# Token mixing, state-space convolution and an eight-expert top-two routed feed-forward layer

A Trainium2 kernel in raw Bass, and a series of changes to it. Each change is traced through the code, then its result is given.

The kernel runs its phases in turn: token mixing, a Hankel-matrix state convolution, the router, the experts and the combination. The router phase walks `NG` = 32 groups of four sequences. In it the tensor engine computes two 1024-wide layers from high and low halves, the Scalar engine applies `relus`, the Vector engine splits each result into halves, and Pool and the Vector engine share the low half of `w2`. The router's buffers reuse space: on the left some of them lie over `y_left`, which SP stores in five slices counted by `left_stored`, and on the right `a2_hi`, `a2_lo` and `w3` lie over the raw copy of `w2`. Order between engines in this phase comes from semaphores such as `hi_done`, `w2_ready`, `relu_done` and `lo_ready`, and from `left_gone`, which waits for the stored slices.

## The inputs

The reference program's inputs, by name, type and shape:

~~~text
x: float32 [128, 125, 256]
L0_tok_Wv: float32 [256, 256]
L0_tok_bv: float32 [256]
L0_tok_Wo: float32 [256, 256]
L0_tok_bo: float32 [256]
L0_tok_decay_w: float32 [32]
L0_attn_log_dt: float32 [256]
L0_attn_log_A_real: float32 [256, 32]
L0_attn_A_imag: float32 [256, 32]
L0_attn_C: float32 [256, 32, 2]
L0_attn_D: float32 [256]
L0_ffn_rW1: float32 [256, 1024]
L0_ffn_rb1: float32 [1024]
L0_ffn_rW2: float32 [1024, 1024]
L0_ffn_rb2: float32 [1024]
L0_ffn_rW3: float32 [1024, 8]
L0_ffn_rb3: float32 [8]
L0_ffn_eW1: float32 [8, 256, 1024]
L0_ffn_eb1: float32 [8, 1024]
L0_ffn_eW2: float32 [8, 1024, 256]
L0_ffn_eb2: float32 [8, 256]
~~~

## The kernel

This version passes the check below. Parts that the changes do not touch are left out, as marked.

~~~python
from contextlib import ExitStack
import concourse.bass as bass
from concourse import mybir
F32 = mybir.dt.float32
F32R = mybir.dt.float32r
BF16 = mybir.dt.bfloat16
I32 = mybir.dt.int32
ALU = mybir.AluOpType
ACT = mybir.ActivationFunctionType
AX = mybir.AxisListType.X
P = 128
B, TIN, C = 128, 125, 256
T = TIN + 1
TAPS = 32
NM = 32
CC = C // P
HID = 1024
HC = HID // P
E = 8
CAP = int(T / E * 1.25)
SL = E * CAP
HSL = SL // 2
EPS = 1e-5
GB = 4
NG = B // GB
GT = GB * T
PAIRS = B // 2
STEP = 4
TURNS = PAIRS // STEP
LPAD = 256
HANKEL = 64
HANKEL_SLOTS = 8
# ... lines 33 to 35 left out
ROUND = 12582912.0
TWO_PI = 6.283185307179586
# ... lines 38 to 40 left out
PI_BELOW = 3.1415925
def wait(eng, sem, value):
    if isinstance(value, int) and value <= 0:
        return
    eng.wait_ge(sem, value)
# ... lines 46 to 81 left out
RSTD_STEPS = 2 + 3 * 3
# ... lines 83 to 86 left out
def phase_tokens(nc, A, scratch, xn, hankel):
    h1_dram, kern_dram, taps_dram = scratch["h1"], scratch["kern"], scratch["taps"]
    with ExitStack() as ctx:
        def sb(name, shape, dt=F32):
            return ctx.enter_context(nc.sbuf_tensor(name, shape, dt))
        def sem(name):
            return ctx.enter_context(nc.semaphore(name))
# ... lines 94 to 107 left out
        PART = 32
# ... lines 109 to 124 left out
        def far(name, shape, dt=F32):
            return far_space.enter_context(nc.sbuf_tensor(name, shape, dt, side="right"))
# ... lines 127 to 137 left out
        NA, NB = 8, 16
# ... lines 139 to 145 left out
        AH = NA // 4
# ... lines 147 to 150 left out
        hankel["rows"] = hankel["space"].enter_context(nc.sbuf_tensor("rows_in", [T, HANKEL, P], F32, side="right"))
        ps_s = [ctx.enter_context(nc.psum_tensor(f"ps_s{n}", [P, 512], F32)) for n in range(STEP)]
        ps_h = [ctx.enter_context(nc.psum_tensor(f"ps_h{n}", [P, 512], F32)) for n in range(STEP)]
# ... lines 154 to 200 left out
            def turn(i, load=True, store=True):
                if load:
                    for k in range(STEP):
                        wait(sp, conv_done, i * STEP + k + 1)
                        load_x(sp, (i + 1) * STEP + k, k)
                if store:
                    for k in range(STEP):
                        v = (i - 1) * STEP + k
                        wait(sp, h1_ready, v + 1)
                        sp.dma_start(h1_dram[:, bass.ds(2 * v, 2), :], h1[:, bass.ds(2 * v, 2), :])\
                          .then_inc(h1_stored[k], 16)
# ... lines 212 to 324 left out
            def turn(i, conv=True, proj=True, norm=True):
                if conv:
                    for k in range(STEP):
                        u = i * STEP + k
                        act.wait_ge(conv_done, u + 1)
                        wait(act, proj_done, u - STEP + 1)
                        act.activation(s_hi[:, k], ps_s[k][:, 0:2 * CC * T], ACT.Copy).then_inc(s_hi_ready, 1)
                for k in range(STEP + 1):
                    if norm and k < STEP:
                        wait_apart(act, h1_stored[k], 16 * (i - 1), passed_act)
                    if proj and k < STEP:
                        v = (i - 1) * STEP + k
                        wait_apart(act, proj_done, v + 1, passed_act)
                        act.copy(h1[:, bass.ds(2 * v, 2), :], ps_h[k][0:T, :].rearrange("p (b c) -> p b c", b=2))\
                           .then_inc(h1_ready, 1)
                    if norm and k > 0:
                        normalise(i - 2, k - 1)
# ... lines 342 to 351 left out
        def _(dve):
# ... lines 353 to 371 left out
            for j in range(2):
                low = slice(PART, 2 * PART)
                ins = dve.tensor_tensor(bias[low, j], ps_b[low, 0:C], bias[low, j].bitcast(F32), ALU.subtract)
            ins.then_inc(weights_ready, 1)
            m = {n: x[:].rearrange("p c n -> p (c n)") for n, x in g.items()}
# ... lines 377 to 394 left out
            def modes():
# ... lines 396 to 409 left out
                ch.step(dve.tensor_tensor(m["t"], m["zi"], m["ii"], ALU.mult))
                ch.step(dve.tensor_tensor(m["den"], m["den"], m["t"], ALU.subtract))
                ch.step(dve.tensor_tensor(m["u"], m["mag"], m["ii"], ALU.mult))
                ch.step(dve.tensor_tensor(m["t"], m["zi"], m["ir"], ALU.mult))
# ... lines 414 to 417 left out
                ch.step(dve.tensor_tensor(m["t"], m["u"], c_im, ALU.mult))
                ch.step(dve.tensor_tensor(m["cr"], m["cr"], m["t"], ALU.subtract))
                ch.step(dve.tensor_scalar(m["cr"], m["cr"], 2.0, None, ALU.mult))
                ch.step(dve.tensor_tensor(m["ci"], m["den"], c_im, ALU.mult))
# ... lines 422 to 424 left out
            def turn(i, conv=True, proj=True):
                if conv:
                    for k in range(STEP):
                        u = i * STEP + k
                        dve.wait_ge(s_hi_ready, u + 1)
                        dve.tensor_tensor(s_lo[:, k], ps_s[k][:, 0:2 * CC * T], s_hi[:, k].bitcast(F32),
                                          ALU.subtract).then_inc(s_lo_ready, 1)
                if proj:
                    for k in range(STEP):
# ... lines 434 to 456 left out
        def _(pe):
# ... lines 458 to 473 left out
            def turn(i, conv_=True, proj=True):
# ... lines 475 to 485 left out
                if proj:
                    for k in range(STEP):
# ... lines 488 to 491 left out
                        for j in range(2):
                            for c in range(CC):
                                n = (j * CC + c) * T
                                last = matmul3(pe, ps_h[k][0:T, j * C:(j + 1) * C], s_hi[:, k, n:n + T],
                                               s_lo[:, k, n:n + T], w_hi[:, c, :], w_lo[:, c, :], False,
                                               j == 1 and c == CC - 1)
                        last.then_inc(proj_done, 1)
            turn(0, proj=False)
# ... lines 500 to 503 left out
def phase_states(nc, A, scratch, xn, hankel, raw1):
    CH = 4
    UNITS = 16
    BANKS = 8
    TURNS_B = C // (CH * UNITS)
    LD = 2
    SLOTS = UNITS // LD
    assert UNITS * CH == HANKEL and SLOTS == HANKEL_SLOTS
    y_dram, rows_in, toep_loaded = scratch["y"], hankel["rows"], hankel["loaded"]
    with ExitStack() as ctx:
        toep = ctx.enter_context(nc.sbuf_tensor("toep", [T, UNITS * CH, T], F32))
        ps = [ctx.enter_context(nc.psum_tensor(f"ps_y{n}", [P, CH, P], F32)) for n in range(BANKS)]
        toep_ready = ctx.enter_context(nc.semaphore("toep_ready"))
        y_done = ctx.enter_context(nc.semaphore("y_done"))
        y_ready = ctx.enter_context(nc.semaphore("y_ready"))
        y_stored = ctx.enter_context(nc.semaphore("y_stored"))
        raw_in = ctx.enter_context(nc.semaphore("raw_in"))
        passed_dve = ctx.enter_context(nc.semaphore("b_passed_dve"))
# ... lines 522 to 524 left out
            def turn(i):
                for s in range(SLOTS):
                    wait(sp, toep_ready, (i - 1) * SLOTS + s + 1)
                    load_hankel(sp, scratch, hankel, i, s)
# ... lines 529 to 534 left out
        def _(dve):
            def turn(i):
                for s in range(SLOTS):
                    dve.wait_ge(toep_loaded[s], 16 * (i + 1))
                    wait_apart(dve, y_done, (i - 1) * UNITS + (s + 1) * LD, passed_dve)
                    h = slice(s * LD * CH, (s + 1) * LD * CH)
                    dve.tensor_copy(toep[:, h, :], rows_in[:, h, T - 1::-1]).then_inc(toep_ready, 1)
            turn(0)
# ... lines 543 to 546 left out
            def turn(i):
                for n in range(UNITS):
                    if n % LD == 0:
                        pe.wait_ge(toep_ready, i * SLOTS + n // LD + 1)
                    wait(pe, y_ready, i * UNITS + n - BANKS + 1)
                    for c in range(CH):
                        h = (i * UNITS + n) * CH + c
                        last = pe.matmul(ps[n % BANKS][0:T, c, :], toep[:, n * CH + c, :], xn[:, :, bass.ds(h, 1)].rearrange("p b o -> p (b o)"),
                                         start=True, stop=True)
                    last.then_inc(y_done, 1)
# ... lines 557 to 560 left out
        def _(act):
            def turn(i):
                for n in range(UNITS):
                    h = (i * UNITS + n) * CH
                    act.wait_ge(y_done, i * UNITS + n + 1)
                    act.copy(xn[:, :, bass.ds(h, CH)], ps[n % BANKS][0:T].rearrange("p h b -> p b h")).then_inc(y_ready, 1)
# ... lines 567 to 570 left out
            for n in range(4):
                b = slice(n * B // 4, (n + 1) * B // 4)
                act.dma_start(y_dram[:, b, 0:P], xn[:, b, 0:P]).then_inc(y_stored, 16)
            with act.Fori(TURNS_B // 2, TURNS_B) as i:
                turn(i)
def phase_router(nc, A, scratch, w, raw, y_left, place, gate):
    h1_dram, y_dram, h2_dram, rows_dram = scratch["h1"], scratch["y"], scratch["h2"], scratch["rows"]
    NT = HC
    RELU = 4
    MM = 4
    with ExitStack() as ctx:
        def sb(name, shape, dt=F32, side="left"):
            return ctx.enter_context(nc.sbuf_tensor(name, shape, dt, side=side))
        def sem(name):
            return ctx.enter_context(nc.semaphore(name))
# ... lines 586 to 594 left out
        logit = sb("logit", [T, GB, E])
        ex = sb("ex", [T, GB, E])
        prob = sb("prob", [T, GB, E])
        key = sb("key", [T, GB, E])
        first = sb("first", [T, GB, E])
        rest = sb("rest", [T, GB, E])
        chosen = sb("chosen", [T, GB, E])
        chosen_bf = sb("chosen_bf", [T, GB * E], BF16)
        m1 = sb("m1", [T, GB])
        m2 = sb("m2", [T, GB])
        w["w1_hi"] = sb("w1_hi", [P, CC, HID], F32R)
        w["w1_lo"] = sb("w1_lo", [P, CC, HID], F32R)
        w["rb1"], w["rb2"], w["rb3"] = sb("rb1", [P, HC]), sb("rb2", [P, HC]), sb("rb3", [P, E])
        raw3 = sb("raw3", [P, HC, E])
        h1 = sb("c_h1", [T, GB, C])
        y = sb("c_y", [T, GB, C])
        h2 = sb("c_h2", [T, GB, C])
        x2 = sb("c_x2", [T, GB, C])
        stats = sb("c_stats", [T, GB, 6])
        mv = sb("c_mv", [T, GB, 2])
        var = sb("c_var", [T, GB])
        rstd = sb("c_rstd", [T, GB])
        newton = sb("c_newton", [T, GB])
        shift = sb("c_shift", [T, GB])
        xT_hi = sb("xT_hi", [P, CC, GT], F32R)
        xT_lo = sb("xT_lo", [P, CC, GT], F32R)
        a2_hi = sb("a2_hi", [P, HC, GT], F32R, side="right")
        a2_lo = sb("a2_lo", [P, HC, GT], F32R, side="right")
        w["w3"] = sb("w3", [P, HC, 2 * E], F32R, side="right")
        relu = sb("relu", [P, RELU, GT], side="right")
        ps_m = [ctx.enter_context(nc.psum_tensor(f"ps_m{n}", [P, 512], F32)) for n in range(MM)]
        ps_x = [ctx.enter_context(nc.psum_tensor(f"ps_x{n}", [P, 512], F32)) for n in range(3)]
        ps_l = ps_x[2]
        ps_r = ctx.enter_context(nc.psum_tensor("ps_r", [P, 512], F32))
        logit_ps = ps_r[0:T, 0:GB * 2 * E].rearrange("p (b e) -> p b e", b=GB)
        pos_ps = ps_r[0:T, GB * 2 * E:GB * 3 * E]
        h1_in = sem("c_h1_in")
        y_in = sem("c_y_in")
        h2_ready = sem("c_h2_ready")
        h2_stored = sem("c_h2_stored")
        stats_done = sem("c_stats_done")
# ... lines 636 to 662 left out
        rows_stored = sem("rows_stored")
        passed_dve = sem("c_passed_dve")
        passed_pe = sem("c_passed_pe")
        small_in = sem("small_in")
        raw2_in = [sem(f"raw2_in{k}") for k in range(HC)]
        hi_done = sem("router_hi_done")
        w1_ready = sem("w1_ready")
        w2_ready = sem("w2_ready")
        w3_ready = sem("w3_ready")
        made = sem("router_consts")
        consts_ready = sem("router_consts_ready")
        block = ctx.enter_context(nc.Block())
        LEFT = [slice(0, 16), slice(112, B), slice(16, 48), slice(48, 80), slice(80, 112)]
        left_stored = [sem(f"left_stored{n}") for n in range(len(LEFT))]
        def left_gone(eng, upto):
            for n in range(upto + 1):
                eng.wait_ge(left_stored[n], 16)
        TILES = 2 * NT
        ROUTE_STEPS = 19
        PIECES = GB * CC
        def bank_of(piece):
            n = piece % 3 * SL
            return ps_x[piece // 3][:, n:n + SL]
        def w2_low(eng, k):
            eng.wait_ge(hi_done, k + 2)
            eng.tensor_tensor(w["w2_lo"][:, k], raw["w2"][:, k], w["w2_hi"][:, k].bitcast(F32), ALU.subtract)\
               .then_inc(w2_ready, 1)
        def groups(eng, turn, before, after):
            before()
# ... lines 692 to 698 left out
        def _(sp):
# ... lines 700 to 710 left out
            def store_left(n):
                sp.dma_start(y_dram[:, LEFT[n], P:C], y_left[:, LEFT[n], P:C]).then_inc(left_stored[n], 16)
            sp.dma_start(h1[:], h1_dram[:, 0:GB, :]).then_inc(h1_in, 16)
            store_left(0)
            store_left(1)
            sp.wait_ge(left_stored[0], 16)
            sp.dma_start(y[:], y_dram[:, 0:GB, :]).then_inc(y_in, 16)
            sp.dma_start(raw3[:], A["L0_ffn_rW3"].rearrange("(k p) n -> p k n", p=P)).then_inc(small_in, 16)
            for name, dst in (("L0_ffn_rb1", w["rb1"]), ("L0_ffn_rb2", w["rb2"])):
                sp.dma_start(dst[:], A[name].rearrange("(k p) -> p k", p=P),
                             allow_slow_non_contiguous=True).then_inc(small_in, 16)
            sp.dma_start(w["rb3"][:], bass.AP(A["L0_ffn_rb3"].tensor, 0, [[0, P], [1, E]])).then_inc(small_in, 16)
            for n in range(2, len(LEFT)):
                store_left(n)
            for k in range(HC):
                sp.dma_start(raw["w2"][:, k], A["L0_ffn_rW2"][k * P:(k + 1) * P]).then_inc(raw2_in[k], 16)
            left_gone(sp, len(LEFT) - 1)
            store_h2(0)
            load(1)
            store_h2(1)
            load(2)
            def turn(g):
                store_rows(g - 1)
                store_h2(g + 1)
                load(g + 2)
# ... lines 736 to 745 left out
        def _(pool):
            left_gone(pool, 0)
            pool.memset(w["ident"][:], 0.0).then_inc(made, 1)
            pool.memset(w["earlier"][:], 1.0).then_inc(made, 1)
            pool.wait_ge(made, 1)
            pool.affine_select(out=w["ident"][:], in_=w["ident"][:], compare_op=ALU.not_equal, fill=1.0, base=0,
                               pattern=[[-1, P]], channel_multiplier=1).then_inc(consts_ready, 1)
            pool.wait_ge(made, 2)
            pool.affine_select(out=w["earlier"][:], in_=w["earlier"][:], compare_op=ALU.is_gt, fill=0.0, base=0,
                               pattern=[[1, T]], channel_multiplier=-1).then_inc(consts_ready, 1)
            pool.iota(w["rank"][:], pattern=[[0, GB], [-1, E]], base=E, channel_multiplier=0,
                      allow_small_or_imprecise_dtypes=True).then_inc(consts_ready, 1)
            pool.iota(w["slot_no"][:], pattern=[[0, GB * E], [1, CAP]], base=0, channel_multiplier=0,
                      allow_small_or_imprecise_dtypes=True).then_inc(consts_ready, 1)
            left_gone(pool, 4)
            for k in range(0, 6, 2):
                w2_low(pool, k)
        @block.scalar
        def _(act):
            def norm(g):
                wait(act, norm_ready, g + 1)
                wait(act, rest_ready, g)
                wait(act, xT_done, g)
                for b in range(GB):
                    act.activation(x2[:, b], h2[:, b], ACT.Identity, bias=shift[:, b:b + 1], scale=rstd[:, b:b + 1])\
                       .then_inc(norm_done, 1)
            def copy_xT(g):
                wait(act, xT_done, g + 1)
                for c in range(CC):
                    act.copy(xT_hi[:, c], ps_x[c][:, 0:GT]).then_inc(xT_hi_ready, 1)
            def relus(g, layer, tiles):
                bias = w["rb1"] if layer == 0 else w["rb2"]
                for t in tiles:
                    n = g * TILES + layer * NT + t
                    act.wait_ge(tile_done, n + 1)
                    wait(act, lo_ready, n - RELU + 1)
                    act.activation(relu[:, t % RELU], ps_m[t % MM][:, 0:GT], ACT.Relu,
                                   bias=bias[:, t:t + 1]).then_inc(relu_done, 1)
            def copy_logT(g):
                wait(act, logT_done, g + 1)
                act.copy(logT[:], ps_l[0:2 * E, 0:GT]).then_inc(logT_copied, 1)
            def exps(g):
                wait(act, exp_ready, g + 1)
                act.activation(ex[:], logit[:], ACT.Exp).then_inc(exp_done, 1)
# ... lines 790 to 795 left out
            def part0(g):
                wait(act, rows_done, g)
                wait(act, norm_done, GB * (g + 1))
                act.copy(x2_part[0][:], x2[:]).then_inc(part0_ready, 1)
            def part1(g):
                wait(act, rest_ready, g + 1)
                act.copy(x2_part[1][:], x2_rest[:]).then_inc(part1_ready, 1)
            def turn(g, route=True, prep=True):
                if route:
                    relus(g, 0, range(NT))
                    copy_logT(g - 1)
                else:
                    relus(g, 0, range(4))
                    left_gone(act, 3)
                    w2_high(range(2))
                    relus(g, 0, [4, 5])
                    w2_high([2, 3])
                    relus(g, 0, [6, 7])
                    w2_high(range(4, HC))
                    act.wait_ge(w2_ready, HC)
                    act.copy(w["w3"][:, :, 0:E], raw3[:]).then_inc(hi_done, 1)
                    left_gone(act, 4)
                relus(g, 1, [0])
                if route:
                    exps(g - 1)
                relus(g, 1, [1, 2, 3])
                if route:
                    copy_rows(g - 1)
                part0(g)
                relus(g, 1, [4])
                if prep:
                    norm(g + 1)
                part1(g)
                relus(g, 1, [5])
                if prep:
                    copy_xT(g + 1)
                relus(g, 1, [6, 7])
            def w2_high(chunks):
                for k in chunks:
                    act.wait_ge(raw2_in[k], 16)
                    act.copy(w["w2_hi"][:, k], raw["w2"][:, k]).then_inc(hi_done, 1)
            def before():
                left_gone(act, 1)
                act.copy(w["w1_hi"][:], raw["w1"][:]).then_inc(hi_done, 1)
                norm(0)
                copy_xT(0)
                act.wait_ge(small_in, 64)
                act.wait_ge(w1_ready, 1)
            def after():
                copy_logT(NG - 1)
                exps(NG - 1)
                copy_rows(NG - 1)
            groups(act, turn, before, after)
        @block.vector
        def _(dve):
# ... lines 851 to 867 left out
            def split_xT(g):
                wait(dve, xT_hi_ready, CC * (g + 1))
                for c in range(CC):
                    dve.tensor_tensor(xT_lo[:, c], ps_x[c][:, 0:GT], xT_hi[:, c].bitcast(F32), ALU.subtract)\
                       .then_inc(xT_ready, 1)
            def splits(g, layer, tiles):
                hi, lo = (a1_hi, a1_lo) if layer == 0 else (a2_hi, a2_lo)
                for t in tiles:
                    n = g * TILES + layer * NT + t
                    dve.wait_ge(relu_done, n + 1)
                    if layer == 1 and t == 0:
                        wait(dve, logT_done, g)
                    dve.tensor_copy(hi[:, t], relu[:, t % RELU]).then_inc(hi_ready, 1)
                    dve.wait_ge(hi_ready, n + 1)
                    dve.tensor_tensor(lo[:, t], relu[:, t % RELU], hi[:, t].bitcast(F32), ALU.subtract)\
                       .then_inc(lo_ready, 1)
            def rest_of_x2(g):
                wait(dve, part0_ready, g + 1)
                wait(dve, part2_ready, g)
                dve.tensor_tensor(x2_rest[:], x2[:], x2_part[0][:], ALU.subtract).then_inc(rest_ready, 1)
            def part2(g):
                wait(dve, part1_ready, g + 1)
                dve.tensor_tensor(x2_part[2][:], x2_rest[:], x2_part[1][:], ALU.subtract).then_inc(part2_ready, 1)
            def over_e(x):
                return x[:].rearrange("p (b o) -> p b o", o=1).to_broadcast((T, GB, E))
# ... lines 893 to 898 left out
            def choose(g):
                ch = Chain(dve, route_chain, g * ROUTE_STEPS)
                wait(dve, logit_done, g + 1)
                bias = w["rb3"][0:T, :].rearrange("p (o e) -> p o e", o=1).to_broadcast((T, GB, E))
                ch.step(dve.tensor_tensor(logit[:], logit_ps[:, :, 0:E], bias, ALU.add))
                ch.step(dve.tensor_tensor(logit[:], logit_ps[:, :, E:2 * E], logit[:], ALU.add))
                ch.step(dve.tensor_reduce(m1[:], logit[:], AX, ALU.max))
                dve.tensor_tensor(logit[:], logit[:], over_e(m1), ALU.subtract).then_inc(exp_ready, 1)
                wait(dve, exp_done, g + 1)
                ch.step(dve.reduce_sum(m2[:], ex[:], AX))
                ch.step(dve.reciprocal(m1[:], m2[:]))
                ch.step(dve.tensor_tensor(prob[:], ex[:], over_e(m1), ALU.mult))
                best(ch, prob[:], first[:])
                ch.step(dve.scalar_tensor_tensor(rest[:], first[:], -2.0, prob[:], ALU.mult, ALU.add))
                best(ch, rest[:], chosen[:])
                ch.step(dve.tensor_tensor(chosen[:], chosen[:], first[:], ALU.add))
                dve.tensor_copy(chosen_bf[:], chosen[:].rearrange("p b e -> p (b e)")).then_inc(chosen_ready, 1)
                dve.tensor_tensor(gate[:, bass.ds(g * GB * E, GB * E)].rearrange("p (b e) -> p b e", b=GB),
                                  prob[:], chosen[:], ALU.mult)
                assert ch.n == ROUTE_STEPS - 1
            def slots(g):
                at = place[:, bass.ds(g * GB * E, GB * E)]
                wait(dve, pos_done, g + 1)
                dve.tensor_scalar(key[:], chosen[:], -1000.0, 1000.0, ALU.mult, ALU.add).then_inc(route_chain, 1)
                dve.wait_ge(route_chain, (g + 1) * ROUTE_STEPS)
                dve.tensor_tensor(at, pos_ps, key[:].rearrange("p b e -> p (b e)"), ALU.add)\
                   .then_inc(place_ready, 1)
                wait(dve, place_ready, g + 1)
                wait(dve, rows_done, g)
                dve.tensor_tensor(onehot[:], w["slot_no"][0:T],
                                  at.rearrange("p (n o) -> p n o", o=1).to_broadcast((T, GB * E, CAP)),
                                  ALU.is_equal).then_inc(onehot_ready, 1)
            def turn(g, route=True, prep=True):
                if not route:
                    left_gone(dve, 2)
                splits(g, 0, range(NT))
                if not route:
                    left_gone(dve, 4)
                    for k in (1, 3, 5, 6, 7):
                        w2_low(dve, k)
                    dve.wait_ge(w2_ready, HC)
                    dve.wait_ge(hi_done, HC + 2)
                    dve.tensor_tensor(w["w3"][:, :, E:2 * E], raw3[:], w["w3"][:, :, 0:E].bitcast(F32), ALU.subtract)\
                       .then_inc(w3_ready, 1)
                    dve.wait_ge(consts_ready, 4)
                splits(g, 1, [0])
                if route:
                    choose(g - 1)
                splits(g, 1, [1])
                if prep:
                    stats_of(g + 1)
                splits(g, 1, [2])
                if route:
                    slots(g - 1)
                splits(g, 1, [3])
                rest_of_x2(g)
                splits(g, 1, [4])
                part2(g)
                splits(g, 1, [5])
                if prep:
                    split_xT(g + 1)
                splits(g, 1, [6, 7])
            def before():
                dve.wait_ge(hi_done, 1)
                dve.tensor_tensor(w["w1_lo"][:], raw["w1"][:], w["w1_hi"][:].bitcast(F32), ALU.subtract)\
                   .then_inc(w1_ready, 1)
                stats_of(0)
                split_xT(0)
            def after():
                choose(NG - 1)
                slots(NG - 1)
            groups(dve, turn, before, after)
        @block.tensor
        def _(pe):
            def transpose_x2(g):
                wait(pe, norm_done, GB * (g + 1))
                wait(pe, rows_copied, PIECES * (g - 1))
                wait(pe, xT_ready, CC * g)
                for c in range(CC):
                    for b in range(GB):
                        last = pe.transpose(ps_x[c][:, b * T:(b + 1) * T], x2[:, b, c * P:(c + 1) * P],
                                            w["ident"][0:T, 0:T])
                last.then_inc(xT_done, 1)
            def layer(g, n_layer, tiles):
                w_hi, w_lo = (w["w1_hi"], w["w1_lo"]) if n_layer == 0 else (w["w2_hi"], w["w2_lo"])
                x_hi, x_lo = (xT_hi, xT_lo) if n_layer == 0 else (a1_hi, a1_lo)
                chunks = CC if n_layer == 0 else HC
                for t in tiles:
                    n = g * TILES + n_layer * NT + t
                    if n_layer == 0 and t == 0:
                        wait(pe, xT_ready, CC * (g + 1))
                    wait(pe, relu_done, n - MM + 1)
                    for k in range(chunks):
                        if n_layer == 1 and t == 0:
                            wait(pe, lo_ready, g * TILES + k + 1)
                        o = slice(t * P, (t + 1) * P)
                        last = matmul3(pe, ps_m[t % MM][:, 0:GT], w_hi[:, k, o], w_lo[:, k, o], x_hi[:, k], x_lo[:, k],
                                       k == 0, k == chunks - 1)
                    last.then_inc(tile_done, 1)
            def logits(g):
                if isinstance(g, int) and g == 0:
                    pe.wait_ge(w3_ready, 1)
                wait(pe, lo_ready, (g + 1) * TILES)
                wait(pe, rows_copied, PIECES * g)
                for k in range(HC):
                    pe.matmul(ps_l[0:2 * E, 0:GT], w["w3"][:, k, :], a2_hi[:, k], start=(k == 0), stop=False)
                    last = pe.matmul(ps_l[0:E, 0:GT], w["w3"][:, k, 0:E], a2_lo[:, k], start=False, stop=(k == HC - 1))
                last.then_inc(logT_done, 1)
            def transpose_logits(g):
                wait(pe, logT_copied, g + 1)
                wait_apart(pe, onehot_ready, g, passed_pe)
                for b in range(GB):
                    last = pe.transpose(ps_r[0:T, b * 2 * E:(b + 1) * 2 * E], logT[:, b * T:(b + 1) * T],
                                        w["ident"][0:2 * E, 0:2 * E])
# ... lines 1013 to 1020 left out
                    c, b = n // GB, n % GB
                    hot = onehot[:, b * E:(b + 1) * E, :].rearrange("p e s -> p (e s)")
                    for part in range(3):
                        last = pe.matmul(bank_of(n), x2_part[part][:, b, c * P:(c + 1) * P], hot, start=(part == 0),
                                         stop=(part == 2))
                last.then_inc(rows_done, 1)
            def turn(g, route=True, prep=True):
                layer(g, 0, range(NT))
                if route:
                    logits(g - 1)
                else:
                    pe.wait_ge(w2_ready, HC)
                    pe.wait_ge(consts_ready, 4)
                layer(g, 1, [0])
                if route:
                    transpose_logits(g - 1)
                layer(g, 1, [1, 2])
                if route:
                    positions(g - 1)
                layer(g, 1, [3])
                if route:
                    gather(g - 1)
                layer(g, 1, [4, 5])
                if prep:
                    transpose_x2(g + 1)
                layer(g, 1, [6, 7])
            def before():
                pe.wait_ge(consts_ready, 1)
                transpose_x2(0)
                pe.wait_ge(w1_ready, 1)
# ... lines 1051 to 1056 left out
def phase_experts(nc, A, scratch, w):
    rows_dram, out_dram = scratch["rows"], scratch["slots"]
    SPT = 4
    TPE = -(-CAP // SPT)
    MM = 4
    RELU = 4
    N = SPT * B
    assert B == P and N == 512
    def slots_of(j):
        return min(SPT, CAP - j * SPT)
    with ExitStack() as ctx:
        def sb(name, shape, dt=F32):
            return ctx.enter_context(nc.sbuf_tensor(name, shape, dt))
        def sem(name):
            return ctx.enter_context(nc.semaphore(name))
# ... lines 1072 to 1087 left out
        ps_m = [ctx.enter_context(nc.psum_tensor(f"ps_d{n}", [P, 512], F32)) for n in range(MM)]
        ps_o = [ctx.enter_context(nc.psum_tensor(f"ps_o{n}", [P, 512], F32)) for n in range(SPT)]
# ... lines 1090 to 1118 left out
        def before(e, j):
            return (e, j - 1) if j else (e - 1, TPE - 1)
        @block.sync
        def _(sp):
# ... lines 1123 to 1144 left out
            def turn(i, first=False, last=False):
                for q in range(2):
                    e = 2 * i + q
                    for j in range(TPE):
                        if j == 0:
                            wait(sp, out_ready, (e - 1) * CAP)
                            load_b2(e, q)
                            if not (last and q == 1):
                                load_w(e + 1)
                        if not (first and q == 0 and j == 0):
                            store(*before(e, j))
                        if j == 3 and not (last and q == 1):
                            load_rows(e + 1)
            in_turns(sp, turn)
# ... lines 1159 to 1162 left out
        def _(pool):
            def split_w(e, q):
# ... lines 1165 to 1168 left out
                wait(pool, w_hi_done, 2 * e)
                pool.tensor_tensor(w1_lo[q][:], w1_raw[:], w1_hi[q][:].bitcast(F32), ALU.subtract).then_inc(w_ready, 1)
                pool.tensor_tensor(w2_lo[q][:], w2_raw[:], w2_hi[q][:].bitcast(F32), ALU.subtract).then_inc(w_ready, 1)
            def split_x(e, j, q):
                n = slots_of(j)
                if j == 0:
                    wait(pool, rows_in, 16 * (e + 1))
                elif isinstance(e, int) and e == 0 and j == 1:
                    pool.wait_ge(x_ready, 1)
                wait_apart(pool, tile_done, HC * (e * TPE + j - 1), passed_pool)
# ... lines 1179 to 1184 left out
                for c in range(CC):
                    src = rows[:, c].rearrange("p (b s) -> p s b", s=CAP)[:, j * SPT:j * SPT + n, :]
                    hi = x_hi[s][:, c, 0:n * B].rearrange("p (s b) -> p s b", s=n)
                    lo = x_lo[s][:, c, 0:n * B].rearrange("p (s b) -> p s b", s=n)
                    ins = pool.tensor_tensor(lo, src, hi.bitcast(F32), ALU.subtract)
                ins.then_inc(x_ready, 1)
            def turn(i, first=False, last=False):
                for q in range(2):
                    for j in range(TPE):
                        if not (first and q == 0 and j == 0):
                            split_x(2 * i + q, j, q)
                        if j == 2 and not (last and q == 1):
                            split_w(2 * i + q + 1, 1 - q)
            in_turns(pool, turn)
# ... lines 1199 to 1211 left out
            def turn(i, first=False, last=False):
                for q in range(2):
                    for j in range(TPE):
                        e, n = 2 * i + q, slots_of(j) * B
                        for t in range(HC):
                            m = (e * TPE + j) * HC + t
                            act.wait_ge(tile_done, m + 1)
                            wait_apart(act, lo_ready, m - RELU + 1, passed_act)
                            act.activation(relu[:, t % RELU, 0:n], ps_m[t % MM][:, 0:n], ACT.Relu,
                                           bias=b1[:, bass.ds(e * HC + t, 1)]).then_inc(relu_done, 1)
            in_turns(act, turn)
        @block.vector
        def _(dve):
            def splits(e, j, q):
                n, s = slots_of(j) * B, (q * TPE + j) % 2
                for t in range(HC):
                    m = (e * TPE + j) * HC + t
                    dve.wait_ge(relu_done, m + 1)
                    dve.tensor_copy(a_hi[s][:, t, 0:n], relu[:, t % RELU, 0:n]).then_inc(hi_ready, 1)
                    dve.wait_ge(hi_ready, m + 1)
                    dve.tensor_tensor(a_lo[s][:, t, 0:n], relu[:, t % RELU, 0:n], a_hi[s][:, t, 0:n].bitcast(F32),
                                      ALU.subtract).then_inc(lo_ready, 1)
            def add_bias(e, j, q):
                if j == 0:
                    wait(dve, b2_in[q], 16 * (e // 2 + 1) if isinstance(e, int) else 8 * (e - q) + 16)
                for r in range(slots_of(j)):
                    wait(dve, out_done, e * CAP + j * SPT + r + 1)
                    wait(dve, out_stored[r], 16 * (e * (TPE if r < slots_of(TPE - 1) else TPE - 1) + j))
                    dve.tensor_tensor(out[:, r], ps_o[r][:, 0:C], b2[:, q], ALU.add).then_inc(out_ready, 1)
            def turn(i, first=False, last=False):
                for q in range(2):
                    for j in range(TPE):
                        e = 2 * i + q
                        splits(e, j, q)
                        if not (first and q == 0 and j == 0):
                            add_bias(*before(e, j), q if j else 1 - q)
            for c in range(CC):
                dve.wait_ge(first_hi, c + 1)
                ins = dve.tensor_tensor(w1_lo[0][:, c], w1_raw[:, c], w1_hi[0][:, c].bitcast(F32), ALU.subtract)
            ins.then_inc(w_ready, 1)
            for c in range(CC):
                dve.wait_ge(first_hi, CC + c + 1)
                ins = dve.tensor_tensor(x_lo[0][:, c].rearrange("p (s b) -> p s b", s=SPT), first_tile(c),
                                        x_hi[0][:, c].rearrange("p (s b) -> p s b", s=SPT).bitcast(F32), ALU.subtract)
            ins.then_inc(x_ready, 1)
            dve.wait_ge(first_hi, 2 * CC + 1)
            dve.tensor_tensor(w2_lo[0][:], w2_raw[:], w2_hi[0][:].bitcast(F32), ALU.subtract).then_inc(w_ready, 1)
            in_turns(dve, turn)
            add_bias(E - 1, TPE - 1, 1)
        @block.tensor
        def _(pe):
# ... lines 1263 to 1265 left out
            def layer1(e, j, q):
                n, s = slots_of(j) * B, (q * TPE + j) % 2
                wait(pe, x_ready, e * TPE + j + 1)
                if j == 0:
                    wait(pe, w_ready, 1 if isinstance(e, int) and e == 0 else 2 * (e + 1))
                for t in range(HC):
                    m = (e * TPE + j) * HC + t
                    wait(pe, relu_done, m - MM + 1)
                    for k in range(CC):
                        o = slice(t * P, (t + 1) * P)
                        last = matmul3(pe, ps_m[t % MM][:, 0:n], w1_hi[q][:, k, o], w1_lo[q][:, k, o],
                                       x_hi[s][:, k, 0:n], x_lo[s][:, k, 0:n], k == 0, k == CC - 1)
# ... lines 1278 to 1294 left out
            def turn(i, first=False, last=False):
                for q in range(2):
                    for j in range(TPE):
                        e = 2 * i + q
                        layer1(e, j, q)
                        if not (first and q == 0 and j == 0):
                            layer2(*before(e, j), q if j else 1 - q)
            in_turns(pe, turn)
            layer2(E - 1, TPE - 1, 1)
def phase_combine(nc, scratch, w, place, gate, result):
    h2_dram, slots_dram = scratch["h2"], scratch["slots"]
    STEP_E = 4
    TURNS_E = NG // STEP_E
    with ExitStack() as ctx:
        def sb(name, shape, dt=F32):
            return ctx.enter_context(nc.sbuf_tensor(name, shape, dt))
        def sem(name):
            return ctx.enter_context(nc.semaphore(name))
# ... lines 1313 to 1318 left out
        ps_t = [[ctx.enter_context(nc.psum_tensor(f"ps_t{n}{h}", [P, 512], F32)) for h in range(2)] for n in range(2)]
        ps_c = [[ctx.enter_context(nc.psum_tensor(f"ps_c{n}{h}", [P, 512], F32)) for h in range(2)] for n in range(2)]
# ... lines 1321 to 1346 left out
            def turn(i, load_next=True):
                for k in range(STEP_E):
                    g = i * STEP_E + k
                    wait(sp, out_ready, 2 * (g + 1))
                    sp.dma_start(result[bass.ds(g * GB, GB)].rearrange("b t c -> t b c"), out[:, k])\
                      .then_inc(out_stored[k], 16)
                    if load_next:
                        load(g + STEP_E, k)
# ... lines 1355 to 1361 left out
            def turn(i):
                for k in range(STEP_E):
                    g = i * STEP_E + k
                    span = bass.ds(g * GB * E, GB * E)
                    wait(pool, mixT_done, g - STEP_E + 1)
                    over = (T, GB * E, CAP)
                    wait(pool, hot_done, g + 1)
                    pool.tensor_tensor(mix[:, k], hot[:, k],
                                       gate[:, span].rearrange("p (n o) -> p n o", o=1).to_broadcast(over),
                                       ALU.mult).then_inc(mix_ready, 1)
# ... lines 1372 to 1403 left out
            def turn(i):
                for k in range(STEP_E):
                    g = i * STEP_E + k
                    wait(act, mixT_done, g + 1)
                    wait(act, sum_done, g - STEP_E + 1)
                    for h in range(2):
                        act.copy(mixT[:, k, h], ps_t[k % 2][h][0:HSL, 0:GT]).then_inc(mixT_ready, 1)
# ... lines 1411 to 1420 left out
            def turn(i, mix=True, mixing=True, ahead=True):
                for k in range(STEP_E):
                    if mix and (ahead or k + 2 < STEP_E):
                        hot_of(i * STEP_E + k + 2, (k + 2) % STEP_E)
                    if mixing:
                        g = (i - 1) * STEP_E + k
                        dve.wait_ge(sum_done, g + 1)
                        wait(dve, h2_in[k], 16 * i)
                        wait(dve, out_stored[k], 16 * (i - 1))
                        for n in range(2):
                            dve.tensor_tensor(out[:, k, 2 * n:2 * n + 2],
                                              ps_c[k % 2][n][0:T, :].rearrange("p (b c) -> p b c", b=2),
                                              h2[:, k, 2 * n:2 * n + 2], ALU.add).then_inc(out_ready, 1)
# ... lines 1434 to 1441 left out
def build(nc, A, result):
    scratch = {
        "taps": nc.dram_tensor("taps_scratch", (1, LPAD), F32).ap(),
        "kern": nc.dram_tensor("kern_scratch", (C, LPAD), F32).ap(),
        "h1": nc.dram_tensor("h1_scratch", (T, B, C), F32).ap(),
        "y": nc.dram_tensor("y_scratch", (T, B, C), F32).ap(),
        "h2": nc.dram_tensor("h2_scratch", (T, B, C), F32).ap(),
        "rows": nc.dram_tensor("rows_scratch", (P, CC * E, B * CAP), F32).ap(),
        "slots": nc.dram_tensor("slots_scratch", (SL, B, C), F32).ap(),
    }
    with ExitStack() as ctx:
        def sb(name, shape, dt=F32):
            return ctx.enter_context(nc.sbuf_tensor(name, shape, dt))
        far_space = ExitStack()
        hankel = {"space": far_space, "loaded": [ctx.enter_context(nc.semaphore(f"toep_loaded{n}"))
                                                 for n in range(HANKEL_SLOTS)]}
        with nc.sbuf_tensor("xn", [T, B, C], F32) as xn:
            phase_tokens(nc, A, scratch, xn, hankel)
            raw1 = far_space.enter_context(nc.sbuf_tensor("raw_w1", [P, CC, HID], F32, side="right"))
            phase_states(nc, A, scratch, xn, hankel, raw1)
        far_space.close()
        with nc.sbuf_tensor("raw_w2", [P, HC, HID], F32, side="right") as raw2:
# ... lines 1464 to 1471 left out
_INS = ["x", "L0_tok_Wv", "L0_tok_bv", "L0_tok_Wo", "L0_tok_bo", "L0_tok_decay_w", "L0_attn_log_dt",
        "L0_attn_log_A_real", "L0_attn_A_imag", "L0_attn_C", "L0_attn_D", "L0_ffn_rW1", "L0_ffn_rb1", "L0_ffn_rW2",
        "L0_ffn_rb2", "L0_ffn_rW3", "L0_ffn_rb3", "L0_ffn_eW1", "L0_ffn_eb1", "L0_ffn_eW2", "L0_ffn_eb2"]
def kernel(**inputs):
# ... lines 1476 to 1480 left out
    for name in _INS:
        a = _np.ascontiguousarray(inputs[name])
        arrays[f"in_{name}"] = a
        args[name] = nc.dram_tensor(f"in_{name}", a.shape, mybir.dt.from_np(a.dtype), kind="ExternalInput").ap()
    result = nc.dram_tensor("result", (B, T, C), F32, kind="ExternalOutput").ap()
# ... lines 1486 to 1489 left out
~~~

## The check

Each version is built for the chip and then run in the instruction-level simulator with its race detector on. The run must end, and the outputs must be finite and agree with the reference within bounds. A version can fail by a data race (a PSUM bank conflict among them), a semaphore race, a deadlock, NaN or inf, wrong values, a read of memory that it has not written, or a refusal by the build. The simulator fills memory that was never written with NaN and refuses most reads of bytes that still belong to an earlier tile.

## Change 1, to the kernel above

~~~diff
--- before.py
+++ after.py
@@ -604,6 +604,7 @@
         m2 = sb("m2", [T, GB])
         w["w1_hi"] = sb("w1_hi", [P, CC, HID], F32R)
         w["w1_lo"] = sb("w1_lo", [P, CC, HID], F32R)
+        w["w3"] = sb("w3", [P, HC, 2 * E], F32R)
         w["rb1"], w["rb2"], w["rb3"] = sb("rb1", [P, HC]), sb("rb2", [P, HC]), sb("rb3", [P, E])
         raw3 = sb("raw3", [P, HC, E])
         h1 = sb("c_h1", [T, GB, C])
@@ -620,7 +621,6 @@
         xT_lo = sb("xT_lo", [P, CC, GT], F32R)
         a2_hi = sb("a2_hi", [P, HC, GT], F32R, side="right")
         a2_lo = sb("a2_lo", [P, HC, GT], F32R, side="right")
-        w["w3"] = sb("w3", [P, HC, 2 * E], F32R, side="right")
         relu = sb("relu", [P, RELU, GT], side="right")
         ps_m = [ctx.enter_context(nc.psum_tensor(f"ps_m{n}", [P, 512], F32)) for n in range(MM)]
         ps_x = [ctx.enter_context(nc.psum_tensor(f"ps_x{n}", [P, 512], F32)) for n in range(3)]
@@ -672,7 +672,7 @@
         made = sem("router_consts")
         consts_ready = sem("router_consts_ready")
         block = ctx.enter_context(nc.Block())
-        LEFT = [slice(0, 16), slice(112, B), slice(16, 48), slice(48, 80), slice(80, 112)]
+        LEFT = [slice(0, 16), slice(16, 48), slice(48, 80), slice(80, 112), slice(112, B)]
         left_stored = [sem(f"left_stored{n}") for n in range(len(LEFT))]
         def left_gone(eng, upto):
             for n in range(upto + 1):
@@ -757,7 +757,7 @@
                       allow_small_or_imprecise_dtypes=True).then_inc(consts_ready, 1)
             pool.iota(w["slot_no"][:], pattern=[[0, GB * E], [1, CAP]], base=0, channel_multiplier=0,
                       allow_small_or_imprecise_dtypes=True).then_inc(consts_ready, 1)
-            left_gone(pool, 4)
+            left_gone(pool, 3)
             for k in range(0, 6, 2):
                 w2_low(pool, k)
         @block.scalar
@@ -806,15 +806,14 @@
                     copy_logT(g - 1)
                 else:
                     relus(g, 0, range(4))
-                    left_gone(act, 3)
+                    left_gone(act, 2)
                     w2_high(range(2))
                     relus(g, 0, [4, 5])
                     w2_high([2, 3])
                     relus(g, 0, [6, 7])
                     w2_high(range(4, HC))
-                    act.wait_ge(w2_ready, HC)
                     act.copy(w["w3"][:, :, 0:E], raw3[:]).then_inc(hi_done, 1)
-                    left_gone(act, 4)
+                    left_gone(act, len(LEFT) - 1)
                 relus(g, 1, [0])
                 if route:
                     exps(g - 1)
@@ -835,7 +834,6 @@
                     act.wait_ge(raw2_in[k], 16)
                     act.copy(w["w2_hi"][:, k], raw["w2"][:, k]).then_inc(hi_done, 1)
             def before():
-                left_gone(act, 1)
                 act.copy(w["w1_hi"][:], raw["w1"][:]).then_inc(hi_done, 1)
                 norm(0)
                 copy_xT(0)
@@ -930,17 +928,18 @@
                                   ALU.is_equal).then_inc(onehot_ready, 1)
             def turn(g, route=True, prep=True):
                 if not route:
-                    left_gone(dve, 2)
+                    left_gone(dve, 1)
                 splits(g, 0, range(NT))
                 if not route:
-                    left_gone(dve, 4)
+                    left_gone(dve, 3)
                     for k in (1, 3, 5, 6, 7):
                         w2_low(dve, k)
-                    dve.wait_ge(w2_ready, HC)
                     dve.wait_ge(hi_done, HC + 2)
                     dve.tensor_tensor(w["w3"][:, :, E:2 * E], raw3[:], w["w3"][:, :, 0:E].bitcast(F32), ALU.subtract)\
                        .then_inc(w3_ready, 1)
                     dve.wait_ge(consts_ready, 4)
+                    dve.wait_ge(w2_ready, HC)
+                    left_gone(dve, len(LEFT) - 1)
                 splits(g, 1, [0])
                 if route:
                     choose(g - 1)
@@ -996,8 +995,6 @@
                                        k == 0, k == chunks - 1)
                     last.then_inc(tile_done, 1)
             def logits(g):
-                if isinstance(g, int) and g == 0:
-                    pe.wait_ge(w3_ready, 1)
                 wait(pe, lo_ready, (g + 1) * TILES)
                 wait(pe, rows_copied, PIECES * g)
                 for k in range(HC):
@@ -1030,6 +1027,7 @@
                     logits(g - 1)
                 else:
                     pe.wait_ge(w2_ready, HC)
+                    pe.wait_ge(w3_ready, 1)
                     pe.wait_ge(consts_ready, 4)
                 layer(g, 1, [0])
                 if route:
~~~

The change moves `w3` to the left side, puts `slice(112, B)` last in `LEFT`, and renumbers, moves or drops several `left_gone`, `w2_ready` and `w3_ready` waits. Two things are to be checked: whether the `y_left` bytes under `w1_hi` are stored before `before()` on the Scalar engine writes it, and whether `relu` is written only where `y_left` is already stored or absent.

The Scalar engine's `before()` now opens with `act.copy(w["w1_hi"][:], raw["w1"][:])`; the removed `left_gone(act, 1)` had covered `slice(112, B)`. In the kernel above, `w1_hi`, `w1_lo`, three biases and `raw3` put 16736 bytes in front of `h1`. SP loads `h1` ahead of `store_left(0)`, so `h1` lies past the 131072 bytes of `y_left`. Hence `w1_hi` starts at byte 114336 or later. The kernel above writes it after `slice(0, 16)` and `slice(112, B)` alone and passes, so the part of `y_left` under its 8192 bytes lies in batches 112 onward, which start at byte 114688. That slice is now `LEFT[4]`, stored last, after `sp.wait_ge(left_stored[0], 16)`. No semaphore joins the copy and this store, so the store's read of `y_left` races with the write of `w1_hi`.

`relu` is on the right. `phase_states` fitted `toep`, `rows_in` and `raw_w1`, 73216 bytes, beside `xn`, while `a2_hi`, `a2_lo` and `relu` need 40320, so `relu` misses `y_left`. It now covers the first 512 bytes of `raw["w2"][:, 0]`, a second fault. That one is met later: `w2_high` awaits `raw2_in[0]`, whose load SP issues after `store_left(4)`.

Verdict: it fails with a data race.

Result: the version failed with a data race.

~~~text
RaceCondition: Single-core race (core 0)
READ(xn) without proper synchronization with prior op WRITE(w1_hi) which is Activation instruction #336, but this READ is only synchronized with Activation instructions through #335. The current op is SDMA packets on HWDGE queue of SP (qSPDynamicHW) engines 0,1,2,3,4,5,6,7,8,9,10,11,12,13 (#239 on engine 0).
Prior Instruction I-2763 : ACT TensorCopy out=[dt.float32r@w1_hi_set:[[2048, 128], [1, 2048]]] in=[dt.float32@raw_w1_set:[[2048, 128], [1, 2048]]]  update:S[router_hi_done]++1
Current Instruction I-2657 :  SP DMACopy out=[dt.float32@y_scratch_set+28800:[[32768, 126], [256, 16], [1, 128]]] in=[dt.float32@xn_set+28800:[[32768, 126], [256, 16], [1, 128]]] queue=qSPDynamicHW mode=Copy oob_is_err=True cce_op=AluOpType.bypass single_packet=False ant_dge_precooked=True  update:S[left_stored4]+=16
~~~

## Change 2, to the kernel above

~~~diff
--- before.py
+++ after.py
@@ -936,7 +936,6 @@
                     left_gone(dve, 4)
                     for k in (1, 3, 5, 6, 7):
                         w2_low(dve, k)
-                    dve.wait_ge(w2_ready, HC)
                     dve.wait_ge(hi_done, HC + 2)
                     dve.tensor_tensor(w["w3"][:, :, E:2 * E], raw3[:], w["w3"][:, :, 0:E].bitcast(F32), ALU.subtract)\
                        .then_inc(w3_ready, 1)
~~~

The change removes the Vector engine's `w2_ready` wait that stands before its `hi_done` wait and its write of the low half of `w3`. Two things are to be checked: whether `hi_done` at `HC + 2` orders the Vector engine after every `w2_ready` increment, and whether what the Vector engine writes afterwards shares no bytes with anything Pool's `w2_low` may still be using.

Only the Scalar engine raises `hi_done`: once for `w1_hi`, eight times in `w2_high`, and once for `w["w3"][:, :, 0:E]`, so the value `HC + 2` = 10 is the `w3` copy. `act.wait_ge(w2_ready, HC)` stands directly ahead of that copy. The Trainium skill's page "PSUM — Partial Sum Buffer" states that the Scalar queue is strict FIFO and that an increment attached to an engine instruction fires on its completion. `w2_ready` receives exactly eight increments: Pool's chunks 0, 2, 4 and the Vector engine's 1, 3, 5, 6, 7. So `hi_done` at 10 already carries `w2_ready` at 8 across to the Vector engine.

`a2_hi` and `a2_lo` take 16128 bytes each and `w3` takes 512, together 32768, the size of `raw_w2`. `w3` falls on the first 512 bytes of chunk 0, which `w2_low(pool, 0)` reads. Pool's three calls are among the eight counted increments, so their reads have completed before the `w3` low half is written. The later `splits(g, 1, [0])`, which writes `a2_hi` and `a2_lo`, follows the same wait on the same engine.

Verdict: it passes the check.

Result: the version passed the check.

## Change 3, to the kernel above

~~~diff
--- before.py
+++ after.py
@@ -604,6 +604,7 @@
         m2 = sb("m2", [T, GB])
         w["w1_hi"] = sb("w1_hi", [P, CC, HID], F32R)
         w["w1_lo"] = sb("w1_lo", [P, CC, HID], F32R)
+        w["w3"] = sb("w3", [P, HC, 2 * E], F32R)
         w["rb1"], w["rb2"], w["rb3"] = sb("rb1", [P, HC]), sb("rb2", [P, HC]), sb("rb3", [P, E])
         raw3 = sb("raw3", [P, HC, E])
         h1 = sb("c_h1", [T, GB, C])
@@ -620,7 +621,6 @@
         xT_lo = sb("xT_lo", [P, CC, GT], F32R)
         a2_hi = sb("a2_hi", [P, HC, GT], F32R, side="right")
         a2_lo = sb("a2_lo", [P, HC, GT], F32R, side="right")
-        w["w3"] = sb("w3", [P, HC, 2 * E], F32R, side="right")
         relu = sb("relu", [P, RELU, GT], side="right")
         ps_m = [ctx.enter_context(nc.psum_tensor(f"ps_m{n}", [P, 512], F32)) for n in range(MM)]
         ps_x = [ctx.enter_context(nc.psum_tensor(f"ps_x{n}", [P, 512], F32)) for n in range(3)]
@@ -936,11 +936,11 @@
                     left_gone(dve, 4)
                     for k in (1, 3, 5, 6, 7):
                         w2_low(dve, k)
-                    dve.wait_ge(w2_ready, HC)
                     dve.wait_ge(hi_done, HC + 2)
                     dve.tensor_tensor(w["w3"][:, :, E:2 * E], raw3[:], w["w3"][:, :, 0:E].bitcast(F32), ALU.subtract)\
                        .then_inc(w3_ready, 1)
                     dve.wait_ge(consts_ready, 4)
+                    dve.wait_ge(w2_ready, HC)
                 splits(g, 1, [0])
                 if route:
                     choose(g - 1)
@@ -996,8 +996,6 @@
                                        k == 0, k == chunks - 1)
                     last.then_inc(tile_done, 1)
             def logits(g):
-                if isinstance(g, int) and g == 0:
-                    pe.wait_ge(w3_ready, 1)
                 wait(pe, lo_ready, (g + 1) * TILES)
                 wait(pe, rows_copied, PIECES * g)
                 for k in range(HC):
@@ -1030,6 +1028,7 @@
                     logits(g - 1)
                 else:
                     pe.wait_ge(w2_ready, HC)
+                    pe.wait_ge(w3_ready, 1)
                     pe.wait_ge(consts_ready, 4)
                 layer(g, 1, [0])
                 if route:
~~~

The change allocates `w3` on the left after `w1_lo`, moves the Vector engine's `w2_ready` wait below its `w3` write, and moves the tensor engine's `w3_ready` wait into its `route=False` turn. Two things are to be checked: whether `w3` and the left buffers shifted behind it are written only over stored or unused `y_left` bytes, and whether `w3_ready` can be reached before layer 1 starts.

`w3` now starts 16384 bytes after `w1_hi`. SP loads `h1` ahead of `store_left(0)`, so in the kernel above `h1` begins past the 131072 bytes of `y_left`, and `w1_hi`, 16736 bytes earlier, begins at 114336 or later. Any `y_left` under `w3` is then in batch 127, part of `LEFT[1]`, which the Scalar engine awaits in `before()`. The buffers behind `w3` move up 512 bytes, to 131232 or later, outside `y_left`. `w3_ready` needs `hi_done` at 10, which takes layer 0's relus and eight `w2_low` calls, nothing of layer 1. Both places hold.

The right side breaks. `a2_hi`, `a2_lo` and `w3` filled exactly the 32768 bytes of `raw_w2`; without `w3`, `relu` moves 512 bytes up. The tail of its slot 3 now covers `raw["w2"][:, 0]`, columns 0 to 127. `relus(g, 0, range(4))` writes slot 3 before `w2_high(range(2))` reads chunk 0, and tile 7 writes it again while `w2_low(pool, 0)` awaits only `hi_done` at 2. `raw_w2` is thus read through bytes that `relu` claims, and the read is refused.

Verdict: it reads memory that it has not written, or goes out of bounds.

Result: the version read memory that it had not written, or went out of bounds.

~~~text
RuntimeError: Attempt to read data for sbuf tensor raw_w2 (id: 73) accessed memory that's potentially conflicting with
  - relu (line 583, 
~~~

## Change 4, to the kernel above

~~~diff
--- before.py
+++ after.py
@@ -757,7 +757,7 @@
                       allow_small_or_imprecise_dtypes=True).then_inc(consts_ready, 1)
             pool.iota(w["slot_no"][:], pattern=[[0, GB * E], [1, CAP]], base=0, channel_multiplier=0,
                       allow_small_or_imprecise_dtypes=True).then_inc(consts_ready, 1)
-            left_gone(pool, 4)
+            left_gone(pool, 3)
             for k in range(0, 6, 2):
                 w2_low(pool, k)
         @block.scalar
@@ -806,7 +806,7 @@
                     copy_logT(g - 1)
                 else:
                     relus(g, 0, range(4))
-                    left_gone(act, 3)
+                    left_gone(act, 2)
                     w2_high(range(2))
                     relus(g, 0, [4, 5])
                     w2_high([2, 3])
~~~

The change lowers Pool's `left_gone` bound before its `w2_low` calls from 4 to 3, and the Scalar engine's before `w2_high` from 3 to 2. Two things are to be checked: whether the `w2_lo` chunks Pool writes overlap no part of `y_left` beyond `LEFT[0]` to `LEFT[3]`, and whether the `w2_hi` chunks overlap none beyond `LEFT[0]` to `LEFT[2]`.

`w2_low(pool, k)` carries `eng.wait_ge(hi_done, k + 2)`. The `w1_hi` copy gives 1 and `w2_high` adds one per chunk in order, so this value means that the Scalar engine has finished chunk k. That copy stands behind `act.wait_ge(raw2_in[k], 16)`. SP issues the load that raises `raw2_in[k]` after `store_left(0)` to `store_left(4)`, on the same queue.

The Trainium skill's page "DMA: Bandwidth & Descriptors" states that a copy issued from SP uses the lowest-numbered k engines, k being the largest divisor up to 16 of the slowest dimension. It adds that rings are consumed in order, and that each engine's semaphore write lands only after all its earlier writes. A store over `T` = 126 partitions uses engines 0 to 13, and a load over 128 uses all 16. So `raw2_in[k]` at 16 means that all five stores have landed and `y_left` has been read. Pool's `w2_lo` writes come after that, `LEFT[4]` included.

For `w2_hi`, the Scalar engine itself awaits `raw2_in[k]` before each chunk, so `LEFT[3]` and `LEFT[4]` are stored wherever the chunk lies.

Verdict: it passes the check.

Result: the version passed the check.

## Change 5, to the kernel above

~~~diff
--- before.py
+++ after.py
@@ -930,17 +930,18 @@
                                   ALU.is_equal).then_inc(onehot_ready, 1)
             def turn(g, route=True, prep=True):
                 if not route:
-                    left_gone(dve, 2)
+                    left_gone(dve, 1)
                 splits(g, 0, range(NT))
                 if not route:
-                    left_gone(dve, 4)
+                    left_gone(dve, 3)
                     for k in (1, 3, 5, 6, 7):
                         w2_low(dve, k)
-                    dve.wait_ge(w2_ready, HC)
                     dve.wait_ge(hi_done, HC + 2)
                     dve.tensor_tensor(w["w3"][:, :, E:2 * E], raw3[:], w["w3"][:, :, 0:E].bitcast(F32), ALU.subtract)\
                        .then_inc(w3_ready, 1)
                     dve.wait_ge(consts_ready, 4)
+                    dve.wait_ge(w2_ready, HC)
+                    left_gone(dve, len(LEFT) - 1)
                 splits(g, 1, [0])
                 if route:
                     choose(g - 1)
~~~

The change lowers the Vector engine's two `left_gone` bounds from 2 to 1 and from 4 to 3, and places its `w2_ready` wait and a full `left_gone` after the `w3` write. Two things are to be checked: whether `a1_hi` and `a1_lo` overlap no `y_left` bytes beyond `LEFT[0]` and `LEFT[1]`, and whether its `w2_lo` chunks overlap none beyond `LEFT[0]` to `LEFT[3]`.

`splits(g, 0, range(NT))` writes `a1_hi[:, t]` and then `a1_lo[:, t]`, eight tiles of 504 words, 16128 bytes per buffer and 32256 for the pair. `LEFT[0]` spans batches 0 to 15, 16384 bytes at 1024 per batch, and `LEFT[1]` is the far end, batches 112 to 127. The first slice cannot hold both buffers. With `a1_hi` in front, `a1_lo` reaches into `slice(16, 48)`, which is `LEFT[2]`, exactly the slice that the wait of the kernel above added.

For tile 0 the Vector engine awaits `relu_done` at 1 and `hi_ready` at 1. The first leads back through `tile_done` to the Scalar engine's `left_gone(act, 1)`, covering `LEFT[0]` and `LEFT[1]`; `left_gone(act, 3)` comes only after four relus. SP issues `store_left(2)` after the small loads, and nothing on that path awaits `left_stored[2]`. The write of `a1_lo` races with the store's read, and `y_dram` can receive split values.

The `w2_lo` chunks are safe: each awaits `hi_done`, behind `raw2_in[k]`, a 16-engine load issued after all five stores.

Verdict: it fails with a data race.

Result: the version failed with a data race.

~~~text
RaceCondition: Single-core race (core 0)
WRITE(a1_lo) without proper synchronization with prior op READ(xn) that updates left_stored2 to 16, but this WRITE only waited on left_stored2 >= 0. The prior op is SDMA packets on HWDGE queue of SP (qSPDynamicHW) engines 0,1,2,3,4,5,6,7,8,9,10,11,12,13 (#237 on engine 0).
Prior Instruction I-2655 :  SP DMACopy out=[dt.float32@y_scratch_set+4224:[[32768, 126], [256, 32], [1, 128]]] in=[dt.float32@xn_set+4224:[[32768, 126], [256, 32], [1, 128]]] queue=qSPDynamicHW mode=Copy oob_is_err=True cce_op=AluOpType.bypass single_packet=False ant_dge_precooked=True  update:S[left_stored2]+=16
[cut]
~~~

## Change 6, to the kernel above

~~~diff
--- before.py
+++ after.py
@@ -996,8 +996,6 @@
                                        k == 0, k == chunks - 1)
                     last.then_inc(tile_done, 1)
             def logits(g):
-                if isinstance(g, int) and g == 0:
-                    pe.wait_ge(w3_ready, 1)
                 wait(pe, lo_ready, (g + 1) * TILES)
                 wait(pe, rows_copied, PIECES * g)
                 for k in range(HC):
@@ -1030,6 +1028,7 @@
                     logits(g - 1)
                 else:
                     pe.wait_ge(w2_ready, HC)
+                    pe.wait_ge(w3_ready, 1)
                     pe.wait_ge(consts_ready, 4)
                 layer(g, 1, [0])
                 if route:
~~~

The change moves the tensor engine's `w3_ready` wait from `logits` for group 0 to the `route=False` branch of `turn`, ahead of layer 1. Two things are to be checked: whether the Scalar and Vector engines can bring `w3_ready` to 1 with only layer 0 of group 0 computed, and whether the `route=False` turn precedes every `logits` call that reads `w3`.

`w3_ready` comes from the Vector engine's write of `w["w3"][:, :, E:2 * E]`, behind `splits(g, 0, range(NT))`, its five `w2_low` calls and `hi_done` at 10. The tensor engine has issued `layer(g, 0, range(NT))` ahead of the moved wait, so all eight layer-0 tiles arrive. The Scalar engine's tiles 4 to 7 await `lo_ready` at 1 to 4, which those splits supply. Its `w2_high` calls bring `hi_done` to 9, enough for every `w2_low`. Pool's chunks 0, 2, 4 and the Vector engine's 1, 3, 5, 6, 7 bring `w2_ready` to 8, and the `w3` copy then gives 10. `relus(g, 1, [0])` comes after that copy, so no step needs layer 1, and the wait closes no circle.

`turn` calls `logits(g - 1)` only under `if route`, so group 0's turn calls none. Besides, `logits(0)` awaits `lo_ready` at `TILES` = 16. Increments 9 to 16 come from layer-1 splits, which the Vector engine, a strict FIFO, issues after writing `w3`. Later groups await more, and `w3_ready` stays at 1, so every read of `w3` follows both of its writes.

Verdict: it passes the check.

Result: the version passed the check.
